# A change to a kernel

A Trainium2 kernel in raw Bass. Each change is traced through the code before it is run; then its result is given, and at the end why.

## The inputs

From the reference program:

~~~python
kernel_name = 'mk_conv_seq_d1_conv_nchw512_r2_6f6ea7'
_drawn_inputs = setup_inputs
def setup_inputs(seed: int=0):
    np.random.seed(seed)
    _w = jnp.asarray
    def _rec_inputs():
        import jax
        import jax.numpy as jnp
        _gk = jax.random.key(seed)
        x = 7.22e-05 + 1 * jax.random.normal(jax.random.fold_in(_gk, 1), (4, 256, 32, 32), jnp.float32)
        return x
    x = _rec_inputs()
    def _L0_conv_setup():
        import jax, jax.numpy as jnp
        import numpy as np
        N_HEADS = 4
        N_GROUPS = 32
        EPS = 1e-05
        def _group_norm(x, w, b):
            bsz, c, h, wd = x.shape
            xg = x.reshape(bsz, N_GROUPS, c // N_GROUPS, h, wd)
            mean = xg.mean(axis=(2, 3, 4), keepdims=True)
            var = xg.var(axis=(2, 3, 4), keepdims=True)
            xg = (xg - mean) * jax.lax.rsqrt(var + EPS)
            x = xg.reshape(bsz, c, h, wd)
            return x * w[None, :, None, None] + b[None, :, None, None]
        def _conv1x1(x, w, b):
            return jnp.einsum('bchw,oc->bohw', x, w) + b[None, :, None, None]
        key = jax.random.key(seed)
        ks = jax.random.split(key, 6)
        c = 256
        x = jax.random.normal(ks[0], (4, c, 32, 32), dtype=jnp.float32)
        s = 1.0 / np.sqrt(c)
        wq = jax.random.normal(ks[1], (c, c), dtype=jnp.float32) * s
        wk = jax.random.normal(ks[2], (c, c), dtype=jnp.float32) * s
        wv = jax.random.normal(ks[3], (c, c), dtype=jnp.float32) * s
        wp = jax.random.normal(ks[4], (c, c), dtype=jnp.float32) * s
        zeros = jnp.zeros((c,), dtype=jnp.float32)
        return {'x': x, 'gn_w': jnp.ones((c,), dtype=jnp.float32), 'gn_b': zeros, 'wq': wq, 'bq': zeros, 'wk': wk, 'bk': zeros, 'wv': wv, 'bv': zeros, 'wp': wp, 'bp': zeros}
    _L0_conv_all = _L0_conv_setup()
    _L0_conv_in = {k: v for k, v in _L0_conv_all.items() if k in ('gn_w', 'gn_b', 'wq', 'bq', 'wk', 'bk', 'wv', 'bv', 'wp', 'bp')}
    del _L0_conv_all
    return {'x': x, 'L0_conv_gn_w': _L0_conv_in['gn_w'], 'L0_conv_gn_b': _L0_conv_in['gn_b'], 'L0_conv_wq': _L0_conv_in['wq'], 'L0_conv_bq': _L0_conv_in['bq'], 'L0_conv_wk': _L0_conv_in['wk'], 'L0_conv_bk': _L0_conv_in['bk'], 'L0_conv_wv': _L0_conv_in['wv'], 'L0_conv_bv': _L0_conv_in['bv'], 'L0_conv_wp': _L0_conv_in['wp'], 'L0_conv_bp': _L0_conv_in['bp']}
def setup_inputs(seed=0):
    import zlib
    import numpy as np
    out = dict(_drawn_inputs(seed))
    spreads = {'L0_conv_gn_w': (1.0, 0.2),
     'L0_conv_gn_b': (0.0, 0.1),
     'L0_conv_bq': (0.0, 0.8),
     'L0_conv_bk': (0.0, 0.8),
     'L0_conv_bv': (0.0, 0.1),
     'L0_conv_bp': (0.0, 0.1)}
    factors = {}
    for name, (base, spread) in spreads.items():
        noise = np.random.default_rng([zlib.crc32(name.encode()), seed]).standard_normal(out[name].shape)
        drawn = base * np.exp(spread * noise) if base else spread * noise
        out[name] = jnp.asarray(drawn.astype(out[name].dtype))
    for name, factor in factors.items():
        out[name] = (out[name] * factor).astype(out[name].dtype)
    return out
~~~

## The kernel

This version passes the check below.

~~~python
from contextlib import ExitStack
import concourse.bass as bass
from concourse import mybir
F32 = mybir.dt.float32
F16 = mybir.dt.float16
ALU = mybir.AluOpType
ACT = mybir.ActivationFunctionType
AX = mybir.AxisListType
def attention_block(nc, x, gn_w, gn_b, wq, bq, wk, bk, wv, bv, wp, bp, out):
    B, C, IH, IW = x.shape
    HW = IH * IW
    P = 128
    HEADS = 4
    D = C // HEADS
    GROUP = C // 32
    CT = C // P
    NK = HW // P
    HALF = HW // 2
    QT = HALF // P
    UNITS = HEADS * 2
    SPU = 4
    CPS = NK // SPU
    SLOTS = UNITS * SPU
    TOTAL = B * SLOTS
    LAG = 4
    TAIL = LAG + 9
    MX_AHEAD = 6
    MXJ = 2 * QT + 1
    PR = 8
    PV = D + 1
    EPS = 1e-5
    Z_SCALE = 512.0
    W_SCALE = 1024.0
    QKV_SCALE = 32.0
    M_SCALE = QKV_SCALE * QKV_SCALE
    O_SCALE = 128.0
    P_LOG = 8.317766166719343
    SM_SCALE = D ** -0.5
    x_v = x.rearrange("b (t p) h w -> b p t (h w)", p=P)
    out_v = out.rearrange("b (t p) h w -> b p t (h w)", p=P)
    JOBS = {0: ("k", 1, 1, 0), 2: ("q", 1, 1, 0), 4: ("v", 1, 0, 0), 5: ("mean", 0, 0, 1), 6: ("o", 1, 1, -1),
            8: ("v", 1, 1, 0), 9: ("var", 0, 0, 1), 10: ("y", 0, 0, -1), 12: ("y", 1, 0, -1), 13: ("o", 0, 0, 0),
            14: ("y", 0, 1, -1), 16: ("k", 0, 0, 1), 17: ("y", 1, 1, -1), 18: ("k", 0, 1, 1), 20: ("q", 0, 0, 1),
            21: ("o", 0, 1, 0), 23: ("q", 0, 1, 1), 24: ("v", 0, 0, 1), 26: ("v", 0, 1, 1), 28: ("k", 1, 0, 1),
            29: ("o", 1, 0, 0), 30: ("q", 1, 0, 1)}
    TAIL_JOBS = {0: ("y", 0, 0, -1), 2: ("y", 1, 0, -1), 4: ("o", 1, 1, -1), 5: ("y", 0, 1, -1), 6: ("y", 1, 1, -1)}
    FIRST_JOBS = [("k", 0, 0), ("k", 0, 1), ("q", 0, 0), ("q", 0, 1), ("k", 1, 0), ("q", 1, 0),
                  ("v", 0, 0), ("v", 0, 1)]
    LONG = ("k", "q", "v", "y")
    ctx = ExitStack()
    with ctx:
        def sb(name, shape, dt=F32):
            return ctx.enter_context(nc.sbuf_tensor(name, shape, dt))
        def sem(name):
            return ctx.enter_context(nc.semaphore(name))
        ident = sb("ident", [P, P])
        group_avg = sb("group_avg", [P, P])
        w_in = {n: sb(f"w_in_{n}", [P, CT, C]) for n in "kqvp"}
        wT = {n: sb(f"wT_{n}", [P, CT, C]) for n in "kqvp"}
        w_sc = {n: sb(f"w_sc_{n}", [P, CT, C]) for n in "kqvp"}
        w_hi = {n: sb(f"w_hi_{n}", [P, CT, C], F16) for n in "kqvp"}
        w_lo = {n: sb(f"w_lo_{n}", [P, CT, C], F16) for n in "kqvp"}
        vec_rows = sb("vec_rows", [6 * CT, P])
        vec_cols = sb("vec_cols", [P, 6 * CT])
        vec = {n: vec_cols[:, CT * m:CT * (m + 1)] for m, n in enumerate(("gn_w", "gn_b", "k", "q", "v", "p"))}
        gam_sc = sb("gam_sc", [P, CT])
        w_gnb = sb("w_gnb", [P, 3, CT])
        bias = {n: sb(f"bias_{n}", [P, CT]) for n in "kqvp"}
        bias_s = {n: sb(f"bias_s_{n}", [P, CT]) for n in "kq"}
        wp_bv = sb("wp_bv", [P, CT])
        xin = sb("xin", [P, CT, HW])
        bn = sb("bn", [P, CT, 2, 6])
        mv = sb("mv", [P, CT, 2])
        gmean = sb("gmean", [P, CT])
        dev = sb("dev", [P, CT])
        dev2 = sb("dev2", [P, CT])
        gvar = sb("gvar", [P, CT])
        veps = sb("veps", [P, CT])
        expo = sb("expo", [P, CT])
        eps = sb("eps", [P, CT])
        first_use = sb("first_use", [P, CT])
        rstd = sb("rstd", [P, CT])
        z_a = sb("z_a", [P, CT])
        z_hi = sb("z_hi", [P, CT, HW], F16)
        z_lo = sb("z_lo", [P, CT, HW], F16)
        e32 = {n: sb(f"e32_{n}", [P, 2, HALF]) for n in "kq"}
        kq_hi = {n: sb(f"st_hi_{n}", [P, HW], F16) for n in "kq"}
        kq_lo = {n: sb(f"st_lo_{n}", [P, HW], F16) for n in "kq"}
        k_both = sb("k_both", [P, HEADS, HW], F16)
        q_twice = sb("q_twice", [P, HEADS, HW], F16)
        k_one = sb("k_one", [D + 1, HEADS, HW], F16)
        q_max = sb("q_max", [D + 1, HEADS, HW], F16)
        v_hi = sb("v_hi", [P, CT, NK, 2, PV], F16)
        v_lo = sb("v_lo", [P, CT, NK, 2, D], F16)
        mx8 = sb("mx8", [P, 2, QT, 2])
        mx4 = sb("mx4", [P, 2, QT])
        shift_row = sb("shift_row", [QT, 2, P], F16)
        p32 = sb("p32", [P, SPU, CPS * HALF])
        p_hi = sb("p_hi", [P, PR, CPS, HALF], F16)
        p_lo = sb("p_lo", [P, PR, CPS, HALF], F16)
        rden = sb("rden", [P, 2, QT])
        o32 = sb("o32", [P, 2, QT, P])
        oT_hi = sb("oT_hi", [P, CT, HW], F16)
        oT_lo = sb("oT_lo", [P, CT, HW], F16)
        y32 = sb("y32", [P, CT, HW])
        xres = sb("xres", [P, CT, HW])
        def pb(name, n=1):
            return ctx.enter_context(nc.psum_tensor(name, [P, 512 * n], F32))
        st = [pb("st0", 2), pb("st1", 2)]
        mxb = [pb("mx0"), pb("mx1")]
        pv = pb("pv")
        gen = pb("gen")
        weight_banks = [st[0][:, 0:512], st[0][:, 512:1024], st[1][:, 0:512], mxb[0]]
        first_banks = [st[0][:, 0:512], st[0][:, 512:1024], st[1][:, 0:512], st[1][:, 512:1024],
                       st[0][:, 0:512], st[0][:, 512:1024], st[1][:, 0:512], st[1][:, 512:1024]]
        pv_v = pv[:, 0:QT * PV].rearrange("p (t n) -> p t n", n=PV)
        s_w = {n: sem(f"s_w_{n}") for n in "kqvp"}
        s_vec = sem("s_vec")
        s_xin = [sem(f"s_xin{t}") for t in range(CT)]
        s_xres = sem("s_xres")
        s_const = sem("s_const")
        s_cfill = sem("s_cfill")
        s_vecT = sem("s_vecT")
        s_cols = sem("s_cols")
        s_wT = sem("s_wT")
        s_gam = sem("s_gam")
        s_wraw = sem("s_wraw")
        s_wsc = sem("s_wsc")
        s_whi = sem("s_whi")
        s_wlo = sem("s_wlo")
        s_gnb = sem("s_gnb")
        s_gnb_v = sem("s_gnb_v")
        s_bias = sem("s_bias")
        s_wpbv = sem("s_wpbv")
        s_mv = sem("s_mv")
        s_gmean = sem("s_gmean")
        s_dev = sem("s_dev")
        s_gvar = sem("s_gvar")
        s_za = sem("s_za")
        s_z32 = sem("s_z32")
        s_zhi = sem("s_zhi")
        s_zlo = [sem(f"s_zlo{t}") for t in range(CT)]
        s_gen_full = sem("s_gen_full")
        s_e32 = {n: sem(f"s_e32_{n}") for n in "kq"}
        s_hi = {n: sem(f"s_hi_{n}") for n in "kqvo"}
        s_lo = {n: sem(f"s_lo_{n}") for n in "kqvo"}
        s_dup = {n: sem(f"s_dup_{n}") for n in "kq"}
        s_first = {n: [sem(f"s_first_{n}{h}") for h in range(2)] for n in "kq"}
        s_first_low = {n: sem(f"s_first_low_{n}") for n in "kq"}
        s_mx_full = sem("s_mx_full")
        s_mx_free = sem("s_mx_free")
        s_shift = sem("s_shift")
        s_shift_dma = sem("s_shift_dma")
        s_st = sem("s_st")
        s_exp = sem("s_exp")
        s_phi = sem("s_phi")
        s_plo_dve = sem("s_plo_dve")
        s_plo_pool = sem("s_plo_pool")
        s_pv = sem("s_pv")
        s_o32 = sem("s_o32")
        s_y = sem("s_y")
        s_yx = sem("s_yx")
        s_out = sem("s_out")
        s_ones = sem("s_ones")
        block = ctx.enter_context(nc.Block())
        def wait(eng, s, v):
            if v > 0:
                eng.wait_ge(s, v)
        def place(G):
            return divmod(G, SLOTS)
        def job_at(G):
            b, g = place(G)
            table = JOBS if b < B else TAIL_JOBS
            if G < 0 or g not in table:
                return None
            kind, i, j, rel = table[g]
            return (kind, i, j, b + rel) if 0 <= b + rel < B else None
        def tail_bank(G):
            return st[0][:, 0:512] if G == TOTAL + max(TAIL_JOBS) else gen
        def nth(i, j, b):
            return 4 * b + 2 * i + j
        def slot_of(G):
            return G if 0 <= G < TOTAL else None
        def maxima_at(G):
            U, n = divmod(G + MX_AHEAD, SPU)
            return (U, 2 * n) if U < B * UNITS else None
        def shift_at(G):
            return (G + 2) // SPU if G % SPU == 2 and (G + 2) // SPU < B * UNITS else None
        def long_at(G):
            todo = job_at(G)
            return todo is not None and todo[0] in LONG
        def unit(U):
            b, u = divmod(U, UNITS)
            return b, 2 * (u // 4) + u % 2, (u // 2) % 2
        def lo_on_dve(G):
            return G % SPU == 1
        def dve_lows(G):
            return sum(lo_on_dve(n) for n in range(G + 1))
        def wait_p_lo(eng, G):
            if lo_on_dve(G):
                wait(eng, s_plo_dve, dve_lows(G))
            else:
                wait(eng, s_plo_pool, G + 1 - dve_lows(G))
        def halves(j):
            return slice(j * HALF, (j + 1) * HALF)
        def v_rows(tile, i, j):
            return tile[:, i, 4 * j:4 * j + 4, :, 0:D].rearrange("p c h d -> p (c h) d")
        def p_of(tile, G):
            return tile[:, G % SPU, :].rearrange("p (c n) -> p c n", n=HALF)
        @block.sync
        def _(sp):
            for t in range(CT):
                sp.dma_start(xin[:, t, :], x_v[0, :, t, :]).then_inc(s_xin[t], 16)
            for n, w in (("v", wv), ("p", wp)):
                sp.dma_start(w_in[n][:, :, :], w.rearrange("(t p) c -> p t c", p=P)).then_inc(s_w[n], 16)
            def load_next(b, t):
                wait(sp, s_zlo[t], b)
                sp.dma_start(xin[:, t, :], x_v[b, :, t, :]).then_inc(s_xin[t], 16)
            def dup(n, p, b, h, signal):
                wait(sp, (s_lo if n == "k" else s_hi)[n], nth(p, 1, b) + 1)
                top, second = (k_both, kq_lo[n]) if n == "k" else (q_twice, kq_hi[n])
                rows = slice(h * D, (h + 1) * D)
                sp.dma_start(top[0:D, 2 * p + h, :], kq_hi[n][rows, :]).then_inc(signal, 16)
                sp.dma_start(top[D:P, 2 * p + h, :], second[rows, :]).then_inc(signal, 16)
            def dup_low(n, p, b, signal):
                wait(sp, s_lo[n], nth(p, 1, b) + 1)
                dst, src = (k_one, kq_hi[n]) if n == "k" else (q_max, kq_lo[n])
                for h in range(2):
                    sp.dma_start(dst[0:D, 2 * p + h, :], src[h * D:(h + 1) * D, :]).then_inc(signal, 16)
            def dup_all(n, p, b):
                for h in range(2):
                    dup(n, p, b, h, s_dup[n])
                dup_low(n, p, b, s_dup[n])
            def shift_to_row(U):
                _, head, half = unit(U)
                wait(sp, s_mx_free, MXJ * (U + 1))
                sp.dma_start(q_max[D:D + 1, head, halves(half)], shift_row[:, U % 2, :]).then_inc(s_shift_dma, 16)
            def store(b, j):
                for i in range(CT):
                    wait(sp, s_yx, 4 * b + 2 * j + i + 1)
                    sp.dma_start(out_v[b, :, i, halves(j)], y32[:, i, halves(j)]).then_inc(s_out, 16)
            def slot(G):
                b, g = place(G)
                U = shift_at(G)
                if U is not None:
                    shift_to_row(U)
                if g == 2 and b < B:
                    dup_all("k", 1, b)
                if g == 4 and b < B:
                    dup_all("q", 1, b)
                if b > 0 and g == (14 if b < B else 3):
                    store(b - 1, 0)
                if b > 0 and g == (19 if b < B else 7):
                    store(b - 1, 1)
                if g in (16, 17) and b + 2 < B:
                    load_next(b + 2, g - 16)
                if g == 23 and b < B:
                    wait(sp, s_yx, 4 * b)
                    sp.dma_start(xres[:, :, :], x_v[b]).then_inc(s_xres, 16)
                if g == 20 and b + 1 < B:
                    dup_all("k", 0, b + 1)
                if g == 25 and b + 1 < B:
                    dup_all("q", 0, b + 1)
            for n in "kq":
                for h in range(2):
                    dup(n, 0, 0, h, s_first[n][h])
            for n in "kq":
                dup_low(n, 0, 0, s_first_low[n])
            for t in range(CT):
                load_next(1, t)
            for n in "kq":
                for signal in (*s_first[n], s_first_low[n]):
                    sp.wait_ge(signal, 16 * 2)
                sp.sem_inc(s_dup[n], 16 * 6)
            shift_to_row(0)
            for G in range(TOTAL + TAIL):
                slot(G)
            sp.wait_ge(s_out, 16 * 4 * B)
        @block.tensor
        def _(pe):
            held = []
            def bank_empty():
                if not held:
                    return
                kind, i, j, b = held.pop()
                if kind in "kq":
                    wait(pe, s_e32[kind], nth(i, j, b) + 1)
                elif kind in "vo":
                    wait(pe, s_lo[kind], nth(i, j, b) + 1)
                elif kind == "y":
                    wait(pe, s_y, 4 * b + i + 2 * j + 1)
                else:
                    wait(pe, {"mean": s_gmean, "var": s_gvar, "gnb": s_gnb, "gnb_v": s_gnb_v, "wpbv": s_wpbv}[kind], b + 1)
            def parts(dst, lhs, rhs, first=True):
                for t in range(CT):
                    (lh, ll), (rh, rl) = lhs(t), rhs(t)
                    for n, (a, c) in enumerate(((lh, rh), (lh, rl), (ll, rh))):
                        yield nc.tensor.matmul(dst, a, c, start=first and t == 0 and n == 0,
                                               stop=t == CT - 1 and n == 2, skip_group_check=True)
            def job(kind, i, j, b, bank=gen):
                if kind in "kqv":
                    for t in range(CT):
                        wait(pe, s_zlo[t], b + 1)
                if kind == "mean":
                    wait(pe, s_mv, b + 1)
                if kind == "var":
                    wait(pe, s_dev, b + 1)
                if kind == "o":
                    wait(pe, s_o32, UNITS * b + 4 * i + 2 * j + 2)
                if kind == "y":
                    wait(pe, s_lo["o"], nth(1, j, b) + 1)
                if bank is gen:
                    bank_empty()
                half = halves(j)
                o = slice(i * P, (i + 1) * P)
                if kind in "kq":
                    for mm in parts(bank[:, :], lambda t: (w_hi[kind][:, t, o], w_lo[kind][:, t, o]),
                                    lambda t: (z_hi[:, t, half], z_lo[:, t, half])):
                        last = mm
                if kind == "v":
                    for c in range(4):
                        k = slice((4 * j + c) * P, (4 * j + c + 1) * P)
                        for mm in parts(bank[:, c * P:(c + 1) * P], lambda t: (z_hi[:, t, k], z_lo[:, t, k]),
                                        lambda t: (w_hi["v"][:, t, o], w_lo["v"][:, t, o]), first=c == 0):
                            last = mm
                if kind == "y":
                    for mm in parts(bank[:, :], lambda t: (w_hi["p"][:, t, o], w_lo["p"][:, t, o]),
                                    lambda t: (oT_hi[:, t, half], oT_lo[:, t, half])):
                        last = mm
                if kind == "o":
                    for q in range(QT):
                        last = nc.tensor.transpose(bank[:, q * P:(q + 1) * P], o32[:, j, q, :], ident[:, :])
                if kind == "mean":
                    last = nc.tensor.matmul(bank[:, 0:CT], group_avg[:, :], mv[:, :, 0], start=True, stop=True)
                if kind == "var":
                    last = nc.tensor.matmul(bank[:, 0:CT], group_avg[:, :], dev2[:, :], start=True, stop=True)
                last.then_inc(s_gen_full, 1)
                if bank is gen:
                    held.append((kind, i, j, b))
            def maximum(U, j):
                _, head, half = unit(U)
                wait(pe, s_mx_free, MXJ * U + j - 1)
                q = half * HALF + (j // 2) * P
                nc.tensor.matmul(mxb[(MXJ * U + j) % 2][:, :], q_twice[:, head, q:q + P],
                                 k_both[:, head, (j % 2) * 512:(j % 2 + 1) * 512],
                                 start=True, stop=True).then_inc(s_mx_full, 1)
            def shift_transpose(U):
                n = MXJ * U + MXJ - 1
                wait(pe, s_mx_free, n - 1)
                wait(pe, s_shift, U + 1)
                nc.tensor.transpose(mxb[n % 2][0:QT, 0:P], mx4[:, U % 2, :], ident[:, :]).then_inc(s_mx_full, 1)
            def scores(G):
                U, s = divmod(G, SPU)
                _, head, half = unit(U)
                q = halves(half)
                if s == 0:
                    wait(pe, s_shift_dma, 16 * (U + 1))
                wait(pe, s_exp, G - 1)
                for c in range(CPS):
                    k = slice((CPS * s + c) * P, (CPS * s + c + 1) * P)
                    dst = st[G % 2][:, c * HALF:(c + 1) * HALF]
                    nc.tensor.matmul(dst, k_both[:, head, k], q_twice[:, head, q], start=True, stop=False)
                    last = nc.tensor.matmul(dst, k_one[:, head, k], q_max[:, head, q], start=False, stop=True)
                last.then_inc(s_st, 1)
            def weigh(G):
                U, s = divmod(G, SPU)
                b, head, _ = unit(U)
                wait(pe, s_phi, G + 1)
                wait_p_lo(pe, G)
                if s == 0:
                    wait(pe, s_o32, U)
                    if U % 4 == 0:
                        wait(pe, s_lo["v"], U // 2 + 2)
                for c in range(CPS):
                    k = CPS * s + c
                    vh, vl = v_hi[:, head // 2, k, head % 2, :], v_lo[:, head // 2, k, head % 2, :]
                    for q in range(QT):
                        qs = slice(q * P, (q + 1) * P)
                        hi, lo = p_hi[:, G % PR, c, qs], p_lo[:, G % PR, c, qs]
                        nc.tensor.matmul(pv_v[:, q, :], hi, vh, start=k == 0 and q == 0,
                                         stop=False, skip_group_check=True)
                        nc.tensor.matmul(pv_v[:, q, 0:D], hi, vl, start=False, stop=False, skip_group_check=True)
                        last = nc.tensor.matmul(pv_v[:, q, :], lo, vh, start=False,
                                                stop=k == NK - 1, skip_group_check=True)
                last.then_inc(s_pv, 1)
            def slot(G):
                if G < TOTAL:
                    scores(G)
                done, top, todo, old = shift_at(G), maxima_at(G), job_at(G), slot_of(G - LAG)
                early = done is not None and long_at(G)
                if early:
                    job(*todo)
                if done is not None:
                    shift_transpose(done)
                if top:
                    U, n = top
                    if n == 0 and U % 4 == 0:
                        for kind in "kq":
                            wait(pe, s_dup[kind], 16 * 6 * (U // 4 + 1))
                    maximum(U, n)
                if todo and not early:
                    job(*todo, tail_bank(G))
                if early and old is not None:
                    weigh(old)
                if top:
                    maximum(U, n + 1)
                if old is not None and not early:
                    weigh(old)
            def transpose_weights(m, n):
                pe.wait_ge(s_w[n], 16)
                for t in range(CT):
                    for o in range(CT):
                        last = nc.tensor.transpose(weight_banks[m][:, t * C + o * P:t * C + (o + 1) * P],
                                                   w_in[n][:, o, t * P:(t + 1) * P], ident[:, :])
                last.then_inc(s_wT, 1)
            def times_column(matrices, signal):
                bank_empty()
                for m, (n, column) in enumerate(matrices):
                    for o in range(CT):
                        for t in range(CT):
                            last = nc.tensor.matmul(gen[:, m * CT + o:m * CT + o + 1],
                                                    wT[n][:, t, o * P:(o + 1) * P], column[:, t:t + 1],
                                                    start=m == o == t == 0, stop=t == CT - 1, skip_group_check=True)
                last.then_inc(s_gen_full, 1)
                held.append((signal, 0, 0, 0))
            pe.wait_ge(s_const, 2)
            pe.wait_ge(s_vec, 16 * 6)
            nc.tensor.transpose(pv[:, 0:6 * CT], vec_rows[:, :], ident[0:6 * CT, 0:6 * CT]).then_inc(s_vecT, 1)
            job("mean", 0, 0, 0)
            transpose_weights(0, "k")
            job("var", 0, 0, 0)
            transpose_weights(1, "q")
            transpose_weights(2, "v")
            pe.wait_ge(s_wraw, 2)
            pe.wait_ge(s_cols, 1)
            times_column([("k", vec["gn_b"]), ("q", vec["gn_b"])], "gnb")
            transpose_weights(3, "p")
            for n, ((kind, i, j), bank) in enumerate(zip(FIRST_JOBS, first_banks)):
                pe.wait_ge(s_wlo, {"k": 1, "q": 2, "v": 3}[kind])
                if n < 3:
                    pe.wait_ge(s_wraw, max(n + 1, 2))
                    pe.wait_ge(s_wsc, (n + 1) * CT)
                if n >= 4:
                    pe.wait_ge(s_e32["k" if n < 6 else "q"], n % 2 + 1)
                job(kind, i, j, 0, bank)
            times_column([("v", vec["gn_b"])], "gnb_v")
            for n in "kq":
                pe.wait_ge(s_first[n][0], 16 * 2)
            pe.wait_ge(s_wraw, 4)
            pe.wait_ge(s_wsc, 4 * CT)
            for j in range(MXJ - 1):
                maximum(0, j)
            pe.wait_ge(s_bias, 3)
            times_column([("p", bias["v"])], "wpbv")
            shift_transpose(0)
            for n in "kq":
                pe.wait_ge(s_first[n][1], 16 * 2)
            for j in range(4):
                maximum(1, j)
            pe.wait_ge(s_e32["k"], 3)
            pe.wait_ge(s_e32["q"], 3)
            pe.wait_ge(s_lo["v"], 2)
            for n in "kq":
                pe.wait_ge(s_first_low[n], 16 * 2)
            pe.wait_ge(s_ones, 2)
            for G in range(TOTAL + TAIL):
                slot(G)
        @block.scalar
        def _(act):
            filled = [0]
            for m, a in enumerate((gn_w, gn_b, bk, bq, bv, bp)):
                act.dma_start(vec_rows[CT * m:CT * (m + 1), :], a.rearrange("(t p) -> t p", p=P)).then_inc(s_vec, 16)
            for n, w in (("k", wk), ("q", wq)):
                act.dma_start(w_in[n][:, :, :], w.rearrange("(t p) c -> p t c", p=P)).then_inc(s_w[n], 16)
            act.wait_ge(s_const, 2)
            nc.scalar.activation(first_use[:, :], eps[:, :], ACT.Exp)
            def bank_full():
                filled[0] += 1
                act.wait_ge(s_gen_full, filled[0])
            def job(kind, i, j, b, bank=gen):
                bank_full()
                if kind in "kq":
                    wait(act, s_lo[kind], nth(i, j, b) - 1)
                    nc.scalar.activation(e32[kind][:, j, :], bank[:, :], ACT.Identity, bias=bias_s[kind][:, i:i + 1],
                                         scale=QKV_SCALE / (Z_SCALE * W_SCALE)).then_inc(s_e32[kind], 1)
                if kind == "v":
                    nc.scalar.activation(v_rows(v_hi, i, j), bank[:, :].rearrange("p (n d) -> p n d", d=D), ACT.Copy,
                                         scale=QKV_SCALE / (Z_SCALE * W_SCALE)).then_inc(s_hi["v"], 1)
                if kind == "o":
                    nc.scalar.activation(oT_hi[:, i, halves(j)], bank[:, :], ACT.Copy, scale=O_SCALE)\
                      .then_inc(s_hi["o"], 1)
                if kind == "y":
                    act.wait_ge(s_bias, 4)
                    wait(act, s_out, 64 * b)
                    nc.scalar.activation(y32[:, i, halves(j)], bank[:, :], ACT.Identity,
                                         bias=bias["p"][:, i:i + 1], scale=1.0 / (O_SCALE * W_SCALE)).then_inc(s_y, 1)
                if kind == "mean":
                    nc.scalar.activation(gmean[:, :], bank[:, 0:CT], ACT.Copy).then_inc(s_gmean, 1)
                if kind == "var":
                    nc.scalar.activation(gvar[:, :], bank[:, 0:CT], ACT.Copy).then_inc(s_gvar, 1)
            def exponent(G):
                wait(act, s_st, G + 1)
                if G >= SPU:
                    wait_p_lo(act, G - SPU)
                nc.scalar.activation(p32[:, G % SPU, :], st[G % 2][:, :], ACT.Exp, scale=SM_SCALE / M_SCALE)\
                  .then_inc(s_exp, 1)
            def p_high(G):
                wait(act, s_exp, G + 1)
                wait(act, s_pv, G + 1 - PR)
                nc.scalar.activation(p_hi[:, G % PR, :, :], p_of(p32, G), ACT.Copy).then_inc(s_phi, 1)
            def slot(G):
                b, g = place(G)
                if G < TOTAL:
                    exponent(G)
                if slot_of(G - 1) is not None:
                    p_high(G - 1)
                todo = job_at(G)
                if todo:
                    job(*todo, tail_bank(G))
                if g in (12, 13) and b + 1 < B:
                    z_high(b + 1, g - 12)
            def z_high(b, t):
                wait(act, s_z32, CT * b + t + 1)
                nc.scalar.activation(z_hi[:, t, :], xin[:, t, :], ACT.Copy).then_inc(s_zhi, 1)
            def from_bank(dst, signal):
                bank_full()
                nc.scalar.activation(dst, gen[:, 0:dst.free_size()], ACT.Copy).then_inc(signal, 1)
            def raw_weights(m, n):
                act.wait_ge(s_wT, m + 1)
                nc.scalar.activation(wT[n][:, :, :], weight_banks[m][:, :].rearrange("p (t o) -> p t o", t=CT),
                                     ACT.Copy).then_inc(s_wraw, 1)
            def split_weights(m, n):
                for t in range(CT):
                    scale = W_SCALE if n == "p" else gam_sc[:, t:t + 1]
                    nc.scalar.activation(w_sc[n][:, t, :], weight_banks[m][:, t * C:(t + 1) * C], ACT.Copy,
                                         scale=scale).then_inc(s_wsc, 1)
                act.wait_ge(s_wsc, CT * (m + 1))
                nc.scalar.activation(w_hi[n][:, :, :], w_sc[n][:, :, :], ACT.Copy).then_inc(s_whi, 1)
            job("mean", 0, 0, 0)
            raw_weights(0, "k")
            job("var", 0, 0, 0)
            raw_weights(1, "q")
            act.wait_ge(s_gam, 1)
            split_weights(0, "k")
            z_high(0, 0)
            z_high(0, 1)
            from_bank(w_gnb[:, 0:2, :].rearrange("p n o -> p (n o)"), s_gnb)
            split_weights(1, "q")
            raw_weights(2, "v")
            split_weights(2, "v")
            raw_weights(3, "p")
            act.wait_ge(s_bias, 2)
            for (kind, i, j), bank in zip(FIRST_JOBS, first_banks):
                job(kind, i, j, 0, bank)
            from_bank(w_gnb[:, 2, :], s_gnb_v)
            split_weights(3, "p")
            from_bank(wp_bv[:, :], s_wpbv)
            for G in range(TOTAL + TAIL):
                slot(G)
        @block.vector
        def _(dve):
            def then(ins):
                dve.drain()
            def row_max(U, j):
                wait(dve, s_mx_full, MXJ * U + j + 1)
                nc.vector.reduce_max(mx8[:, U % 2, j // 2, j % 2:j % 2 + 1], mxb[(MXJ * U + j) % 2][:, :], AX.X)\
                  .then_inc(s_mx_free, 1)
            def join_max(U):
                wait(dve, s_mx_free, MXJ * U + 2 * QT)
                nc.vector.tensor_tensor(mx4[:, U % 2, :], mx8[:, U % 2, :, 0], mx8[:, U % 2, :, 1], ALU.max)\
                  .then_inc(s_shift, 1)
            def row_out(U):
                n = MXJ * U + MXJ - 1
                wait(dve, s_mx_full, n + 1)
                wait(dve, s_shift_dma, 16 * (U - 1))
                nc.vector.tensor_scalar(shift_row[:, U % 2, :], mxb[n % 2][0:QT, 0:P], -1.0 / M_SCALE,
                                        P_LOG / SM_SCALE, ALU.mult, ALU.add).then_inc(s_mx_free, 1)
            def low(kind, i, j, b):
                wait(dve, s_hi[kind], nth(i, j, b) + 1)
                if kind in "kq":
                    half = halves(j)
                    nc.vector.tensor_tensor(kq_lo[kind][:, half], e32[kind][:, j, :], kq_hi[kind][:, half],
                                            ALU.subtract).then_inc(s_lo[kind], 1)
                    return
                if kind == "v":
                    hi, lo, scale = v_rows(v_hi, i, j), v_rows(v_lo, i, j), QKV_SCALE / (Z_SCALE * W_SCALE)
                    full = low_bank[0][:, :].rearrange("p (n d) -> p n d", d=D)
                else:
                    hi, lo, scale = oT_hi[:, i, halves(j)], oT_lo[:, i, halves(j)], O_SCALE
                    full = low_bank[0][:, :]
                nc.vector.scalar_tensor_tensor(out=lo, in0=full, scalar=scale, in1=hi, op0=ALU.mult,
                                               op1=ALU.subtract).then_inc(s_lo[kind], 1)
            low_bank = [gen]
            def p_low(G):
                wait(dve, s_phi, G + 1)
                nc.vector.tensor_tensor(p_lo[:, G % PR, :, :], p_of(p32, G), p_hi[:, G % PR, :, :], ALU.subtract)\
                  .then_inc(s_plo_dve, 1)
            def normalise(U):
                _, head, half = unit(U)
                wait(dve, s_pv, SPU * (U + 1))
                then(nc.vector.reciprocal(rden[:, U % 2, :], pv_v[:, :, D]))
                nc.vector.tensor_tensor(o32[:, half, :, (U % 2) * D:(U % 2 + 1) * D], pv_v[:, :, 0:D],
                                        rden[:, U % 2, :].unsqueeze(2).to_broadcast([P, QT, D]), ALU.mult)\
                  .then_inc(s_o32, 1)
            def channel_stats(b, t):
                wait(dve, s_xin[t], 16 * (b + 1))
                for n in range(2):
                    then(nc.vector.bn_stats(bn[:, t, n, :], xin[:, t, n * 512:(n + 1) * 512]))
                ins = nc.vector.bn_aggr(mv[:, t, :], bn[:, t, :, :].rearrange("p n s -> p (n s)"))
                if t == CT - 1:
                    ins.then_inc(s_mv, 1)
            def about_group_mean(b):
                wait(dve, s_gmean, b + 1)
                wait(dve, s_mv, b + 1)
                then(nc.vector.tensor_tensor(dev[:, :], mv[:, :, 0], gmean[:, :], ALU.subtract))
                then(nc.vector.tensor_tensor(dev[:, :], dev[:, :], dev[:, :], ALU.mult))
                nc.vector.tensor_tensor(dev2[:, :], dev[:, :], mv[:, :, 1], ALU.add).then_inc(s_dev, 1)
            def z_of(b, t):
                wait(dve, s_za, b + 1)
                nc.vector.tensor_scalar(xin[:, t, :], xin[:, t, :], gmean[:, t:t + 1], z_a[:, t:t + 1],
                                        ALU.subtract, ALU.mult).then_inc(s_z32, 1)
            def z_low(b):
                wait(dve, s_zhi, CT * (b + 1))
                nc.vector.tensor_tensor(z_lo[:, CT - 1, :], xin[:, CT - 1, :], z_hi[:, CT - 1, :], ALU.subtract)\
                  .then_inc(s_zlo[CT - 1], 1)
            def residual(i, j, b):
                wait(dve, s_y, 4 * b + i + 2 * j + 1)
                wait(dve, s_xres, 16 * (b + 1))
                nc.vector.tensor_tensor(y32[:, i, halves(j)], y32[:, i, halves(j)], xres[:, i, halves(j)], ALU.add)\
                  .then_inc(s_yx, 1)
            def slot(G):
                b, g = place(G)
                s = G % SPU
                old = slot_of(G - LAG - 1)
                if old is not None and old % SPU == SPU - 1:
                    normalise(old // SPU)
                done, top = shift_at(G), maxima_at(G)
                early = done is not None and long_at(G)
                U, n = top or (None, None)
                todo = job_at(G - 1)
                if early and todo and todo[0] in "kqvo":
                    low(*todo)
                if done is not None:
                    row_out(done)
                if top:
                    row_max(U, n)
                if not early and todo and todo[0] in "kqvo":
                    low(*todo)
                if todo and todo[0] == "y" and G > TOTAL:
                    residual(*todo[1:])
                if top:
                    row_max(U, n + 1)
                if slot_of(G - 2) is not None and lo_on_dve(G - 2):
                    p_low(G - 2)
                if top and n == 2 * QT - 2:
                    join_max(U)
                if b + 1 < B:
                    if g in (0, 2):
                        channel_stats(b + 1, g // 2)
                    if g == 6:
                        about_group_mean(b + 1)
                    if g in (11, 12):
                        z_of(b + 1, g - 11)
                    if g == 14:
                        z_low(b + 1)
            nc.vector.memset(v_hi[:, :, :, :, D], QKV_SCALE).then_inc(s_ones, 1)
            for t in range(CT):
                channel_stats(0, t)
            dve.wait_ge(s_vecT, 1)
            nc.vector.tensor_copy(vec_cols[:, :], pv[:, 0:6 * CT]).then_inc(s_cols, 1)
            dve.wait_ge(s_cols, 1)
            nc.vector.tensor_scalar(gam_sc[:, :], vec["gn_w"], W_SCALE, None, ALU.mult).then_inc(s_gam, 1)
            about_group_mean(0)
            for t in range(CT):
                z_of(0, t)
            z_low(0)
            dve.wait_ge(s_gnb, 1)
            for m, n in enumerate("kq"):
                then(nc.vector.tensor_tensor(bias[n][:, :], w_gnb[:, m, :], vec[n], ALU.add))
                nc.vector.tensor_scalar(bias_s[n][:, :], bias[n][:, :], QKV_SCALE, None, ALU.mult)\
                  .then_inc(s_bias, 1)
            for kind, i, j in FIRST_JOBS[:4]:
                low(kind, i, j, 0)
            dve.wait_ge(s_gnb_v, 1)
            nc.vector.tensor_tensor(bias["v"][:, :], w_gnb[:, 2, :], vec["v"], ALU.add).then_inc(s_bias, 1)
            for j in range(MXJ - 1):
                row_max(0, j)
            join_max(0)
            row_out(0)
            for j in range(4):
                row_max(1, j)
            for (kind, i, j), bank in zip(FIRST_JOBS[4:], first_banks[4:]):
                low_bank[0] = bank
                low(kind, i, j, 0)
            low_bank[0] = gen
            dve.wait_ge(s_wpbv, 1)
            nc.vector.tensor_tensor(bias["p"][:, :], wp_bv[:, :], vec["p"], ALU.add).then_inc(s_bias, 1)
            for G in range(TOTAL + TAIL):
                slot(G)
        @block.gpsimd
        def _(pool):
            def then(ins):
                pool.drain()
            def norm_factors(b):
                wait(pool, s_gvar, b + 1)
                then(nc.gpsimd.tensor_tensor(veps[:, :], gvar[:, :], eps[:, :], ALU.add))
                then(nc.gpsimd.tensor_tensor(rstd[:, :], veps[:, :], expo[:, :], ALU.pow))
                then(nc.gpsimd.tensor_tensor(z_a[:, :], rstd[:, :], rstd[:, :], ALU.mult))
                then(nc.gpsimd.tensor_tensor(z_a[:, :], z_a[:, :], veps[:, :], ALU.mult))
                then(nc.gpsimd.tensor_scalar(z_a[:, :], z_a[:, :], -0.5 * Z_SCALE, 1.5 * Z_SCALE, ALU.mult, ALU.add))
                nc.gpsimd.tensor_tensor(z_a[:, :], z_a[:, :], rstd[:, :], ALU.mult).then_inc(s_za, 1)
            def z_low(b):
                wait(pool, s_zhi, CT * b + 1)
                nc.gpsimd.tensor_tensor(z_lo[:, 0, :], xin[:, 0, :], z_hi[:, 0, :], ALU.subtract).then_inc(s_zlo[0], 1)
            def high(kind, i, j, b):
                wait(pool, s_e32[kind], nth(i, j, b) + 1)
                wait(pool, s_dup[kind], 16 * 6 * (2 * b + i))
                nc.gpsimd.tensor_copy(kq_hi[kind][:, halves(j)], e32[kind][:, j, :]).then_inc(s_hi[kind], 1)
            def residual(i, j, b):
                wait(pool, s_y, 4 * b + i + 2 * j + 1)
                wait(pool, s_xres, 16 * (b + 1))
                nc.gpsimd.tensor_tensor(y32[:, i, halves(j)], y32[:, i, halves(j)], xres[:, i, halves(j)], ALU.add)\
                  .then_inc(s_yx, 1)
            def p_low(G):
                wait(pool, s_phi, G + 1)
                nc.gpsimd.tensor_tensor(p_lo[:, G % PR, :, :], p_of(p32, G), p_hi[:, G % PR, :, :], ALU.subtract)\
                  .then_inc(s_plo_pool, 1)
            def slot(G):
                b, g = place(G)
                todo = job_at(G - 1)
                if todo and todo[0] in "kq":
                    high(*todo)
                if slot_of(G - 2) is not None and not lo_on_dve(G - 2):
                    p_low(G - 2)
                if todo and todo[0] == "y" and G <= TOTAL:
                    residual(*todo[1:])
                if b + 1 < B:
                    if g == 10:
                        norm_factors(b + 1)
                    if g == 13:
                        z_low(b + 1)
            nc.gpsimd.memset(ident[:, :], 0.0).then_inc(s_cfill, 1)
            nc.gpsimd.memset(group_avg[:, :], 1.0 / GROUP).then_inc(s_cfill, 1)
            nc.gpsimd.memset(expo[:, :], -0.5).then_inc(s_cfill, 1)
            nc.gpsimd.memset(eps[:, :], EPS).then_inc(s_cfill, 1)
            pool.wait_ge(s_cfill, 4)
            nc.gpsimd.affine_select(out=ident[:, :], in_=ident[:, :], compare_op=ALU.not_equal, fill=1.0, base=0,
                                    pattern=[[-1, P]], channel_multiplier=1).then_inc(s_const, 1)
            blocks = group_avg[:, :].rearrange("p (g n) -> p g n", n=GROUP)
            then(nc.gpsimd.affine_select(out=blocks, in_=blocks, compare_op=ALU.is_ge, fill=0.0, base=0,
                                         pattern=[[-GROUP, P // GROUP], [0, GROUP]], channel_multiplier=1))
            nc.gpsimd.affine_select(out=blocks, in_=blocks, compare_op=ALU.is_ge, fill=0.0, base=GROUP - 1,
                                    pattern=[[GROUP, P // GROUP], [0, GROUP]], channel_multiplier=-1)\
              .then_inc(s_const, 1)
            pool.drain()
            nc.gpsimd.memset(k_one[D:D + 1, :, :], M_SCALE).then_inc(s_ones, 1)
            pool.drain()
            def low_weights(m, n):
                pool.wait_ge(s_whi, m + 1)
                nc.gpsimd.tensor_tensor(w_lo[n][:, :, :], w_sc[n][:, :, :], w_hi[n][:, :, :], ALU.subtract)\
                  .then_inc(s_wlo, 1)
            norm_factors(0)
            low_weights(0, "k")
            z_low(0)
            low_weights(1, "q")
            low_weights(2, "v")
            for kind, i, j in FIRST_JOBS[:6]:
                high(kind, i, j, 0)
            low_weights(3, "p")
            for G in range(TOTAL + TAIL):
                slot(G)
_INS = ["x", "L0_conv_gn_w", "L0_conv_gn_b", "L0_conv_wq", "L0_conv_bq", "L0_conv_wk", "L0_conv_bk",
        "L0_conv_wv", "L0_conv_bv", "L0_conv_wp", "L0_conv_bp"]
def kernel(**inputs):
    import numpy as _np
    import concourse.bacc as _bacc
    from concourse import mybir as _mybir
    from concourse.bass_utils import run_bass_kernel_spmd as _run
    nc = _bacc.Bacc("TRN2", target_bir_lowering=False, num_devices=1)
    arrays, args = {}, []
    for name in _INS:
        a = _np.ascontiguousarray(inputs[name])
        arrays[f"in_{name}_dram"] = a
        args.append(nc.dram_tensor(f"in_{name}_dram", a.shape, _mybir.dt.from_np(a.dtype), kind="ExternalInput").ap())
    shape = inputs["x"].shape
    args.append(nc.dram_tensor("out_0_dram", shape, _mybir.dt.float32, kind="ExternalOutput").ap())
    attention_block(nc, *args)
    r = _run(nc, [arrays], core_ids=[0])
    return r.results[0]["out_0_dram"]
~~~

## The check

Each version is built for the chip and then run in the instruction-level simulator with its race detector on. The run must end, and the outputs must be finite and agree with the reference within bounds. A version can fail by a data race, a semaphore race, a deadlock, NaN or inf, wrong values, a read of memory that it has not written, or a refusal by the build. The simulator fills memory that was never written with NaN and refuses most reads of bytes that still belong to an earlier tile.

## Change 1, to the kernel above

~~~diff
--- before.py
+++ after.py
@@ -38,11 +38,11 @@
     SM_SCALE = D ** -0.5
     x_v = x.rearrange("b (t p) h w -> b p t (h w)", p=P)
     out_v = out.rearrange("b (t p) h w -> b p t (h w)", p=P)
-    JOBS = {0: ("k", 1, 1, 0), 2: ("q", 1, 1, 0), 4: ("v", 1, 0, 0), 5: ("mean", 0, 0, 1), 6: ("o", 1, 1, -1),
-            8: ("v", 1, 1, 0), 9: ("var", 0, 0, 1), 10: ("y", 0, 0, -1), 12: ("y", 1, 0, -1), 13: ("o", 0, 0, 0),
-            14: ("y", 0, 1, -1), 16: ("k", 0, 0, 1), 17: ("y", 1, 1, -1), 18: ("k", 0, 1, 1), 20: ("q", 0, 0, 1),
-            21: ("o", 0, 1, 0), 23: ("q", 0, 1, 1), 24: ("v", 0, 0, 1), 26: ("v", 0, 1, 1), 28: ("k", 1, 0, 1),
-            29: ("o", 1, 0, 0), 30: ("q", 1, 0, 1)}
+    JOBS = {0: ("k", 1, 1, 0), 1: ("y", 0, 0, -1), 2: ("q", 1, 1, 0), 3: ("y", 1, 0, -1), 4: ("mean", 0, 0, 1),
+            5: ("o", 1, 1, -1), 7: ("y", 0, 1, -1), 8: ("var", 0, 0, 1), 9: ("y", 1, 1, -1), 10: ("v", 1, 0, 0),
+            12: ("v", 1, 1, 0), 14: ("o", 0, 0, 0), 17: ("k", 0, 0, 1), 18: ("k", 0, 1, 1), 19: ("q", 0, 0, 1),
+            20: ("q", 0, 1, 1), 21: ("o", 0, 1, 0), 23: ("v", 0, 0, 1), 25: ("v", 0, 1, 1), 27: ("k", 1, 0, 1),
+            28: ("q", 1, 0, 1), 29: ("o", 1, 0, 0)}
     TAIL_JOBS = {0: ("y", 0, 0, -1), 2: ("y", 1, 0, -1), 4: ("o", 1, 1, -1), 5: ("y", 0, 1, -1), 6: ("y", 1, 1, -1)}
     FIRST_JOBS = [("k", 0, 0), ("k", 0, 1), ("q", 0, 0), ("q", 0, 1), ("k", 1, 0), ("q", 1, 0),
                   ("v", 0, 0), ("v", 0, 1)]
@@ -193,7 +193,7 @@
             b, u = divmod(U, UNITS)
             return b, 2 * (u // 4) + u % 2, (u // 2) % 2
         def lo_on_dve(G):
-            return G % SPU == 1
+            return G % SPU == 0
         def dve_lows(G):
             return sum(lo_on_dve(n) for n in range(G + 1))
         def wait_p_lo(eng, G):
@@ -248,18 +248,18 @@
                     dup_all("k", 1, b)
                 if g == 4 and b < B:
                     dup_all("q", 1, b)
-                if b > 0 and g == (14 if b < B else 3):
+                if b > 0 and g == (5 if b < B else 3):
                     store(b - 1, 0)
-                if b > 0 and g == (19 if b < B else 7):
+                if b > 0 and g == (11 if b < B else 7):
                     store(b - 1, 1)
-                if g in (16, 17) and b + 2 < B:
-                    load_next(b + 2, g - 16)
-                if g == 23 and b < B:
+                if g in (17, 18) and b + 2 < B:
+                    load_next(b + 2, g - 17)
+                if g == 27 and b < B:
                     wait(sp, s_yx, 4 * b)
                     sp.dma_start(xres[:, :, :], x_v[b]).then_inc(s_xres, 16)
-                if g == 20 and b + 1 < B:
+                if g == 21 and b + 1 < B:
                     dup_all("k", 0, b + 1)
-                if g == 25 and b + 1 < B:
+                if g == 22 and b + 1 < B:
                     dup_all("q", 0, b + 1)
             for n in "kq":
                 for h in range(2):
@@ -517,8 +517,8 @@
                 todo = job_at(G)
                 if todo:
                     job(*todo, tail_bank(G))
-                if g in (12, 13) and b + 1 < B:
-                    z_high(b + 1, g - 12)
+                if g in (13, 14) and b + 1 < B:
+                    z_high(b + 1, g - 13)
             def z_high(b, t):
                 wait(act, s_z32, CT * b + t + 1)
                 nc.scalar.activation(z_hi[:, t, :], xin[:, t, :], ACT.Copy).then_inc(s_zhi, 1)
@@ -657,11 +657,11 @@
                 if b + 1 < B:
                     if g in (0, 2):
                         channel_stats(b + 1, g // 2)
-                    if g == 6:
+                    if g == 5:
                         about_group_mean(b + 1)
                     if g in (11, 12):
                         z_of(b + 1, g - 11)
-                    if g == 14:
+                    if g == 15:
                         z_low(b + 1)
             nc.vector.memset(v_hi[:, :, :, :, D], QKV_SCALE).then_inc(s_ones, 1)
             for t in range(CT):
@@ -735,9 +735,9 @@
                 if todo and todo[0] == "y" and G <= TOTAL:
                     residual(*todo[1:])
                 if b + 1 < B:
-                    if g == 10:
+                    if g == 9:
                         norm_factors(b + 1)
-                    if g == 13:
+                    if g == 14:
                         z_low(b + 1)
             nc.gpsimd.memset(ident[:, :], 0.0).then_inc(s_cfill, 1)
             nc.gpsimd.memset(group_avg[:, :], 1.0 / GROUP).then_inc(s_cfill, 1)
~~~

### Trace

1. The diff, in order.
 - `JOBS`: new slots for most of the projection, statistic, `o` and `y` jobs. Touches `gen`, `s_gen_full`, `e32`, `v_hi`, `oT_hi`, `y32`, `z_hi`.
 - `lo_on_dve`: residue 1 becomes 0. Touches `p_lo`, `s_plo_dve`, `s_plo_pool`.
 - SP: stores 14/19 become 5/11, `load_next` 16/17 becomes 17/18, `xres` 23 becomes 27, dups 20/25 become 21/22.
 - ACT `z_high`: 12/13 becomes 13/14.
 - DVE: `about_group_mean` 6 becomes 5, `z_low` 15 instead of 14.
 - Pool: `norm_factors` 10 becomes 9, `z_low` 14 instead of 13.

2. Is the table complete and in `nth` order? Both tables hold 22 entries with distinct keys. The k jobs run (0,0) at 17, (0,1) at 18, (1,0) at 27, (1,1) at 0 of the next batch; q at 19, 20, 28, 2; v at 23, 25, then 10, 12; o at 14, 21, 29, then 5; y at 1, 3, 7, 9 as i+2j = 0, 1, 2, 3. Every counter meets its indices in order. PE and ACT walk the same table, so `filled` matches `s_gen_full`. Batch 0 skips rel = -1 and batch 3 skips rel = 1. `TAIL_JOBS` supplies the last y(0,0), y(1,0), o(1,1), y(0,1), y(1,1).

3. Can v at 10 and 12 meet the overwriting of `z_hi`? `z_high` waits only `s_z32`, so nothing in it names PE. In ACT slot 12, however, `job("v",1,1)` runs `bank_full()`, which waits for the last matmul of that job; `z_high(b+1, 0)` is issued in slot 13. All PE readers of z for batch b (the last of them k at 0, q at 2, v at 10 and 12) precede that increment on PE, and matmuls complete in program order by the Trainium skill's TensorE page. For `z_lo`, Pool at 14 waits `s_zhi` at CT*(b+1)+1 and DVE at 15 waits CT*(b+2), both downstream. Had z_high stayed at 12 it would still have followed the job, so the margin is one slot.

4. v consumers. `weigh(16)` runs in PE slot 20 and waits `s_lo["v"]` >= 4; v(1,1) has its low in DVE slot 13, making 4. For the next batch, `weigh(32)` in slot 36 waits 6, supplied by 23 and 25. Overwrite of head pair 1 in slot 10 follows the previous batch's `weigh(31)`, in slot 35, that is g = 3; ACT's `bank_full` carries that order. Pair 0 at 23 follows `weigh(15)` in slot 19.

5. Do the o jobs have their units? `normalise(U)` is in DVE slot 4U+8. o(0,0) needs U=1: slot 12, job 14. o(0,1) needs U=3: 20, job 21. o(1,0) needs U=5: 28, job 29. o(1,1) needs U=7: 36, g = 4, job g = 5; its `s_pv` 32 comes from PE slot 35. No cycle. Reuse of `o32`: normalise(4) at 24 waits `s_pv` 20, from PE slot 23, after the transpose at 14; normalise(10) at 48 likewise waits on PE slot 47, after the transpose at 37. y j=0 at 1 and 3 waits `s_lo["o"]` for o(1,0), low in DVE slot 30; y j=1 at 7 waits the low of 5, done in DVE slot 6. The `oT_hi` halves are rewritten at 14, 21, 29 and 5, each behind the y reading that half.

6. Adjacent jobs on `gen`: slots 0 to 5 are now consecutive. The holders k, y, q, y, mean are released by ACT alone, in the same slot. v and o holders need a DVE low in the next slot; their successors are 10 to 12, 12 to 14, 14 to 17, 21 to 23, 23 to 25, 25 to 27, 29 to 32, 5 to 7. None is adjacent, so PE never waits on a low that sits behind its own shift or maximum. Early slots are 2, 10 and 18. At 18 DVE runs the low of k(0,0) before `row_out`; it needs Pool slot 18 and ACT slot 17, both free of PE's later work.

7. Statistics chain for b+1: channel stats at DVE 0 and 2; PE mean at 4 waits `s_mv`; ACT writes `gmean`; DVE 5; PE var at 8; ACT `gvar`; Pool 9; DVE `z_of` at 11 and 12; ACT 13 and 14; Pool 14, DVE 15; SP reload at 17 and 18 waits `s_zlo` = b+2; PE k at 17. Could `gmean` be overwritten while `z_of(b)` reads it? ACT had already waited `s_z32` for both halves in `z_high(b)`. The same wait stands between the old `z_a` readers and Pool's rewrite, through `s_gvar`. Forward in every link.

8. `p_low` ownership. For G=0: `dve_lows` 1, Pool count 0. G=1: 1 and 1. G=5: 2 and 4. DVE runs p_low(G-2) in slots 2 mod 4, after `row_out` and both `row_max`. PE in such an early slot runs `weigh(G-4)` before the second maximum; that G-4 is 2 mod 4, a Pool low from Pool slot G-2. `exponent(G)` with G = 4 needs p_low(0) from DVE slot 2, which needs `s_phi` 1 from ACT slot 1. `weigh(4)` in PE slot 8 needs DVE slot 6. A cycle through the maxima banks was the suspicion; PE's two maxima in slot 2 depend only on `row_max`, `row_out` and earlier work.

9. Dups. k pair 0 at SP 21 waits the low from DVE slot 19; the last reader of heads 0 and 1, `scores(15)`, precedes PE job 18. q at 22 follows `shift_to_row(6)` and waits lows from DVE 21. PE needs both at slot 26, where `maximum(8,0)` waits 288. High of k(1,0) in Pool slot 28 waits `s_dup` = 96*(2(b+1)+1), from SP 21; q(1,0) in slot 29 waits SP 22. Groups of 96 stay separated by these waits, so no partial sum stands for a full one, the hazard the Trainium skill's DMA page names.
 `e32` at 17 to 20: the write for index n waits `s_lo` = n-1, so the same half two uses back is finished.

10. Output. ACT y at 1 waits `s_out` 64*(b-1); those stores left in slots 5 and 11 a batch earlier. SP's store at 5 waits residuals in Pool slots 2 and 4, at 11 those in 8 and 10. Pool slot 10 rests on PE 9, whose shift U=2 left SP at 6, so SP cannot block itself. `xres` at 27 waits `s_yx` 4b, reached at Pool 10, and serves residual slot 34. In the tail DVE takes the residuals, G > 128, and Pool takes those with G <= 128, so no residual falls between the engines.

11. The riskiest new access is `z_hi` rewritten one slot after the late v(1,1); `act.wait_ge(s_gen_full, filled[0])` in ACT slot 12 closes it. No operand shape or bank changes. No fault was found, so the forecast is a clean run.

Verdict before the run: it passes the check (chance of passing: 92 in 100).

### Result

The version passed the check. It also gave the right result on a Trainium2 chip.

## Why change 1 passed

A near version failed with a data race:

~~~text
RaceCondition: Single-core race (core 0)
READ(z_hi) without proper synchronization with prior op WRITE(z_hi) which is Activation instruction #74, but this READ is only synchronized with Activation instructions through #73.
Prior Instruction I-6170 : ACT Activation wait:S[s_z32]>=3 out=[dt.float16@z_hi_set:[[2048, 128], [1, 1024]]] in=[dt.float32@xin_set:[[2048, 128], [1, 1024]], 0, 1, 0] func=ActivationFunctionType.Copy  update:S[s_zhi]++1
[cut]
~~~

From that version to this one:

~~~diff
--- before.py
+++ after.py
@@ -39,7 +39,7 @@
     x_v = x.rearrange("b (t p) h w -> b p t (h w)", p=P)
     out_v = out.rearrange("b (t p) h w -> b p t (h w)", p=P)
-    JOBS = {0: ("k", 1, 1, 0), 1: ("y", 0, 0, -1), 2: ("q", 1, 1, 0), 3: ("y", 1, 0, -1), 5: ("o", 1, 1, -1),
-            7: ("y", 0, 1, -1), 8: ("mean", 0, 0, 1), 9: ("y", 1, 1, -1), 10: ("var", 0, 0, 1), 11: ("v", 1, 0, 0),
-            13: ("o", 0, 0, 0), 15: ("v", 1, 1, 0), 17: ("k", 0, 0, 1), 18: ("k", 0, 1, 1), 19: ("q", 0, 0, 1),
+    JOBS = {0: ("k", 1, 1, 0), 1: ("y", 0, 0, -1), 2: ("q", 1, 1, 0), 3: ("y", 1, 0, -1), 4: ("mean", 0, 0, 1),
+            5: ("o", 1, 1, -1), 7: ("y", 0, 1, -1), 8: ("var", 0, 0, 1), 9: ("y", 1, 1, -1), 10: ("v", 1, 0, 0),
+            12: ("v", 1, 1, 0), 14: ("o", 0, 0, 0), 17: ("k", 0, 0, 1), 18: ("k", 0, 1, 1), 19: ("q", 0, 0, 1),
             20: ("q", 0, 1, 1), 21: ("o", 0, 1, 0), 23: ("v", 0, 0, 1), 25: ("v", 0, 1, 1), 27: ("k", 1, 0, 1),
             28: ("q", 1, 0, 1), 29: ("o", 1, 0, 0)}
@@ -658,8 +658,8 @@
                     if g in (0, 2):
                         channel_stats(b + 1, g // 2)
-                    if g == 9:
+                    if g == 5:
                         about_group_mean(b + 1)
-                    if g in (12, 13):
-                        z_of(b + 1, g - 12)
+                    if g in (11, 12):
+                        z_of(b + 1, g - 11)
                     if g == 15:
                         z_low(b + 1)
@@ -736,5 +736,5 @@
                     residual(*todo[1:])
                 if b + 1 < B:
-                    if g == 11:
+                    if g == 9:
                         norm_factors(b + 1)
                     if g == 14:
~~~

The delicate point is `z_hi`, which has one copy. `z_high(b+1, t)` waits only on `s_z32`, and for z the PE's v job waits only on `s_zlo[t]` >= b + 1 (its `bank_empty()` concerns `gen`), so neither wait orders the overwrite against a late read of batch b.

The rule: before ACT issues `z_high` it must have waited, directly or through another engine, for the last reader of z for batch b; in the code `bank_full()` for that reader does this. Here `12: ("v", 1, 1, 0)` is that reader. ACT's `act.wait_ge(s_gen_full, filled[0])` in slot 12 waits for the increment on its last matmul, and z_high follows in slots 13 and 14. The Trainium skill states that matmuls complete in program order, so the earlier reads are covered too.

The near version had `15: ("v", 1, 1, 0)`, while `if g in (13, 14)` is absent from the diff and so unchanged. The overwrite therefore came first. The message's I-6170 waits `S[s_z32]>=3`; CT*b + t + 1 = 3 gives b = 1, t = 0, so it is z_high(1, 0). The reader's name is cut, but both `z_low` calls wait on `s_zhi` and the jobs of batch 1 wait on `s_zlo` of 2, so the one later reader left unordered is batch 0's v(1,1) on PE, whose `s_zlo` wait of 1 was already met. Ordered that way, it would also multiply the wrong batch's z. Moving that job from 15 to 12 removes the fault.

The trace in hindsight. The forecast was right. Step 3 decided it: it found that `z_high` has no wait on PE, and closed the gap with ACT's slot 12 `bank_full()`. Step 11 named the same access as the riskiest, and the near version failed on that buffer. The recounts of 22 jobs, normalise at 4U+8, the wait of 288 and the `p_low` counts all hold. The pass settles for the simulator the doubts about cycles in steps 6, 8 and 10; the chip run separately gave a right result.

To carry over. When jobs in a software pipeline are reordered, find the last reader of each single-copy buffer and check that the engine overwriting it has already waited, directly or through another engine, on that reader's completion (or, where it is itself the reader, has waited or drained); a wait for the new data alone does not protect the old unless its signal itself comes after that completion.
